# Direct weight loads by subject id, routing split into rank and weigh phases, and accumulation and output add split by PSUM bank across all engines

A Trainium2 kernel in raw Bass, reviewed for correctness before it was run.

## The reference

~~~python
import numpy as np
import jax
import jax.numpy as jnp
def _softmax(x, axis=-1):
    return jax.nn.softmax(x, axis=axis)
def _gelu(x):
    return jax.nn.gelu(x, approximate=True)
def _silu(x):
    return jax.nn.silu(x)
def _sigmoid(x):
    return jax.nn.sigmoid(x)
def _layernorm(x, axis=-1, eps=1e-05):
    m = jnp.mean(x, axis=axis, keepdims=True)
    v = jnp.var(x, axis=axis, keepdims=True)
    return (x - m) / jnp.sqrt(v + eps)
def _scatter_add(tgt, idx, src, axis=0):
    return tgt.at[idx].add(src)
def _segment_sum(src, seg, n):
    return jax.ops.segment_sum(src, seg, n)
kernel_name = 'mk_adaln_ffn_d1_seqx_r8_664633'
def setup_inputs(seed: int=0):
    np.random.seed(seed)
    _w = jnp.asarray
    def _rec_inputs():
        import jax
        import jax.numpy as jnp
        _rk = jax.random.key(seed)
        x = -7.109e-05 + 0.9999 * jax.random.normal(jax.random.fold_in(_rk, 1), (64, 32, 512), jnp.float32)
        _lenS = 32 - jax.random.randint(jax.random.fold_in(_rk, 7), (64,), 0, max(1, 32 // 4) + 1, jnp.int32)
        _lenS2 = 32 - jax.random.randint(jax.random.fold_in(_rk, 8), (64,), 0, max(1, 32 // 4) + 1, jnp.int32)
        itok_B_0_30 = jax.random.randint(jax.random.fold_in(_rk, 11), (64,), 0, 31, jnp.int32)
        return (x, itok_B_0_30)
    x, itok_B_0_30 = _rec_inputs()
    def _L0_cond_setup():
        import jax, jax.numpy as jnp
        import numpy as np
        B, C, D, T, S = (64, 32, 32, 512, 32)
        key = jax.random.key(seed)
        k1, k2, k3 = jax.random.split(key, 3)
        x = jax.random.normal(k1, (B, C, T), dtype=jnp.float32)
        subjects = jax.random.randint(k2, (B,), 0, S, dtype=jnp.int64)
        weights = jax.random.normal(k3, (S, C, D), dtype=jnp.float32) * (1.0 / np.sqrt(C))
        return {'x': x, 'subjects': subjects, 'weights': weights}
    _L0_cond_all = _L0_cond_setup()
    _L0_cond_in = {k: v for k, v in _L0_cond_all.items() if k in ('weights',)}
    del _L0_cond_all
    def _L0_ffn_setup():
        import jax, jax.numpy as jnp
        import numpy as np
        RANKS = (8, 16, 32, 64)
        TOPK = 1
        SCALING = 1.0 / 4
        key = jax.random.key(seed)
        ks = jax.random.split(key, 7)
        D_IN, D_OUT, MAX_R, N_RANKS = (512, 512, 64, len(RANKS))
        B_, S_ = (4, 256)
        return {'hidden_states': jax.random.normal(ks[0], (B_, S_, D_IN), jnp.float32), 'W': jax.random.normal(ks[1], (D_OUT, D_IN), jnp.float32) * 0.02, 'b': jax.random.normal(ks[2], (D_OUT,), jnp.float32) * 0.02, 'A': jax.random.normal(ks[3], (MAX_R, D_IN), jnp.float32) * 0.02, 'B': jnp.zeros((D_OUT, MAX_R), jnp.float32) + jax.random.normal(ks[4], (D_OUT, MAX_R), jnp.float32) * 0.02, 'gate_w': jax.random.normal(ks[5], (N_RANKS, D_IN), jnp.float32) * 0.02, 'gate_b': jax.random.normal(ks[6], (N_RANKS,), jnp.float32) * 0.02}
    _L0_ffn_all = _L0_ffn_setup()
    _L0_ffn_in = {k: v for k, v in _L0_ffn_all.items() if k in ('W', 'b', 'A', 'B', 'gate_w', 'gate_b')}
    del _L0_ffn_all
    return {'x': x, 'itok_B_0_30': itok_B_0_30, 'L0_cond_weights': _L0_cond_in['weights'], 'L0_ffn_W': _L0_ffn_in['W'], 'L0_ffn_b': _L0_ffn_in['b'], 'L0_ffn_A': _L0_ffn_in['A'], 'L0_ffn_B': _L0_ffn_in['B'], 'L0_ffn_gate_w': _L0_ffn_in['gate_w'], 'L0_ffn_gate_b': _L0_ffn_in['gate_b']}
def reference(x, itok_B_0_30, L0_cond_weights, L0_ffn_W, L0_ffn_b, L0_ffn_A, L0_ffn_B, L0_ffn_gate_w, L0_ffn_gate_b):
    import jax
    import jax.numpy as jnp
    def _L0_cond_ref(x, subjects, weights):
        import jax, jax.numpy as jnp
        import numpy as np
        B, C, D, T, S = (64, 32, 32, 512, 32)
        w = weights[subjects]
        return jnp.einsum('bct,bcd->bdt', x, w)
    def _L0_ffn_ref(hidden_states, W, b, A, B, gate_w, gate_b):
        import jax, jax.numpy as jnp
        import numpy as np
        RANKS = (8, 16, 32, 64)
        TOPK = 1
        SCALING = 1.0 / 4
        bsz, seq, d_in = hidden_states.shape
        out = jnp.einsum('bsd,od->bso', hidden_states, W) + b
        x = hidden_states.reshape(-1, d_in)
        scores = x @ gate_w.T + gate_b
        probs = jax.nn.softmax(scores, axis=-1)
        routing_weights, selected = jax.lax.top_k(probs, TOPK)
        routing_weights = routing_weights / jnp.sum(routing_weights, axis=-1, keepdims=True)
        lora_outputs = jnp.stack([x @ A[:r, :].T @ B[:, :r].T for r in RANKS], axis=1)
        sel = jnp.take_along_axis(lora_outputs, selected[:, :, None], axis=1)
        final = jnp.sum(sel * routing_weights[:, :, None], axis=1)
        return out + final.reshape(bsz, seq, -1)
    x = x + _L0_ffn_ref(_L0_cond_ref(x, itok_B_0_30, L0_cond_weights), L0_ffn_W, L0_ffn_b, L0_ffn_A, L0_ffn_B, L0_ffn_gate_w, L0_ffn_gate_b)
    return x
_drawn_inputs = setup_inputs
def setup_inputs(seed=0):
    import zlib
    import numpy as np
    out = dict(_drawn_inputs(seed))
    spreads = {}
    factors = {'L0_ffn_b': 3.188, 'L0_ffn_gate_b': 27.801}
    for name, (base, spread) in spreads.items():
        noise = np.random.default_rng([zlib.crc32(name.encode()), seed]).standard_normal(out[name].shape)
        drawn = base * np.exp(spread * noise) if base else spread * noise
        out[name] = jnp.asarray(drawn.astype(out[name].dtype))
    for name, factor in factors.items():
        out[name] = (out[name] * factor).astype(out[name].dtype)
    return out
~~~

## The kernel before

This version passed the check below.

~~~python
import concourse.bass as bass
from concourse import mybir
from contextlib import ExitStack
def kernel_body(
    nc: bass.Bass,
    x: bass.AP,
    subject: bass.AP,
    cond_w: bass.AP,
    wag: bass.AP,
    lora_bt: bass.AP,
    lin_b: bass.AP,
    gate_b: bass.AP,
    out: bass.AP,
):
    f32 = mybir.dt.float32
    f32r = mybir.dt.float32r
    i32 = mybir.dt.int32
    ALU = mybir.AluOpType
    ACT = mybir.ActivationFunctionType
    AX = mybir.AxisListType
    P = 128
    NB, C, T = x.shape
    QB = P // C
    NG = NB // QB
    KT = T // P
    R = lora_bt.shape[0]
    NR = gate_b.shape[1]
    RANKS = (8, 16, 32, 64)
    COLS = T + R + NR
    HALF = T // 2
    BANK = 512
    TAIL = COLS - HALF
    UN = 4
    LAST = NG // UN - 1
    x_rows = x.rearrange("b c t -> (b c) t")
    out_rows = out.rearrange("b c t -> (b c) t")
    w_rows = cond_w.rearrange("s c d -> (s c) d")
    ctx = ExitStack()
    with ctx:
        def sb(name, shape, dt=f32):
            return ctx.enter_context(nc.sbuf_tensor(name, shape, dt))
        def pb(name, shape):
            return ctx.enter_context(nc.psum_tensor(name, shape, f32))
        def sem(name):
            return ctx.enter_context(nc.semaphore(name))
        x_sb = [sb(f"x_sb{i}", [P, T]) for i in range(UN)]
        out_sb = [sb(f"out_sb{i}", [P, T]) for i in range(2)]
        ids = sb("ids", [P, NG], i32)
        chan = sb("chan", [P, 1], i32)
        chan_f = sb("chan_f", [P, 1])
        rows = sb("rows", [P, NG], i32)
        w_gat = [sb(f"w_gat{i}", [P, C]) for i in range(UN)]
        w_bd = [sb(f"w_bd{i}", [P, P]) for i in range(UN)]
        wag_raw = sb("wag_raw", [P, KT, COLS])
        wag_hi = sb("wag_hi", [P, KT, COLS], f32r)
        wag_lo = sb("wag_lo", [P, KT, COLS], f32r)
        bt_raw = sb("bt_raw", [P, T])
        bt_hi = sb("bt_hi", [P, T], f32r)
        bt_lo = sb("bt_lo", [P, T], f32r)
        bias_raw = sb("bias_raw", [P, T])
        bias_hi = sb("bias_hi", [P, T])
        gate_bias = sb("gate_bias", [P, NR])
        ident = sb("ident", [P, P])
        block_no = sb("block_no", [P, R])
        order = sb("order", [P, NR])
        h_hi = [sb(f"h_hi{i}", [P, T], f32r) for i in range(2)]
        h_lo = [sb(f"h_lo{i}", [P, T], f32r) for i in range(2)]
        score = sb("score", [P, NR])
        top = sb("top", [P, 1])
        shifted = [sb(f"shifted{i}", [P, NR]) for i in range(2)]
        picked = sb("picked", [P, NR])
        first = sb("first", [P, 1])
        expd = [sb(f"expd{i}", [P, NR]) for i in range(2)]
        expsum = [sb(f"expsum{i}", [P, 1]) for i in range(2)]
        inv_sum = sb("inv_sum", [P, 1])
        prob = sb("prob", [P, NR])
        prob_top = sb("prob_top", [P, 1])
        inv_top = sb("inv_top", [P, 1])
        mask = sb("mask", [P, R])
        u_raw = sb("u_raw", [P, R])
        u_sel = [sb(f"u_sel{i}", [P, 2 * R]) for i in range(2)]
        u_hilo = sb("u_hilo", [P, P], f32r)
        u_one = sb("u_one", [P, P], f32r)
        h_ps = [pb(f"h_ps{i}", [P, T]) for i in range(2)]
        acc = [pb(f"acc{i}", [P, 2 * BANK]) for i in range(2)]
        u_ps = pb("u_ps", [P, BANK])
        Y0 = BANK - HALF
        U0 = Y0 + T
        S0 = U0 + R
        ids_in = sem("ids_in")
        wag_in = [sem(f"wag_in{k}") for k in range(KT)]
        bt_in = sem("bt_in")
        bias_in = sem("bias_in")
        gate_in = sem("gate_in")
        x_in = [sem(f"x_in{i}") for i in range(UN)]
        stored = [sem(f"stored{i}") for i in range(2)]
        gathered = [sem(f"gathered{i}") for i in range(UN)]
        chan_made = sem("chan_made")
        rows_made = sem("rows_made")
        zeroed = sem("zeroed")
        w_ready = sem("w_ready")
        const_made = sem("const_made")
        u_one_made = sem("u_one_made")
        bt_zeroed = sem("bt_zeroed")
        wag_hi_made = sem("wag_hi_made")
        wag_lo_made = sem("wag_lo_made")
        bt_hi_made = sem("bt_hi_made")
        bt_lo_made = sem("bt_lo_made")
        mixed = sem("mixed")
        h_hi_made = sem("h_hi_made")
        h_lo_made = sem("h_lo_made")
        main_done = sem("main_done")
        shift_made = sem("shift_made")
        exp_done = sem("exp_done")
        route_step = sem("route_step")
        u_sel_made = sem("u_sel_made")
        u_turned = sem("u_turned")
        u_copied = sem("u_copied")
        y_ready = sem("y_ready")
        added = sem("added")
        def at(n, r):
            return n + r // UN, r % UN
        def count(n, r):
            return n * UN + r
        block = ctx.enter_context(nc.Block())
        @block.sync
        def _(sp):
            def load_x(n, r):
                sp.dma_start(x_sb[r][:, :], x_rows[bass.ds(count(n, r) * P, P), :]).then_inc(x_in[r], 16)
            for q in range(QB):
                sp.dma_start(ids[q * C:(q + 1) * C, :], subject[q:q + 1, :].to_broadcast([C, NG])).then_inc(ids_in, 16)
            load_x(0, 0)
            for k in range(KT):
                sp.dma_start(wag_raw[:, k, :], wag[k * P:(k + 1) * P, :]).then_inc(wag_in[k], 16)
            load_x(0, 1)
            sp.dma_start(gate_bias[:, :], gate_b.to_broadcast([P, NR])).then_inc(gate_in, 16)
            sp.dma_start(bt_raw[0:R, :], lora_bt[:, :]).then_inc(bt_in, 16)
            sp.dma_start(bt_raw[R:2 * R, :], lora_bt[:, :]).then_inc(bt_in, 16)
            sp.dma_start(bias_raw[64:65, :], lin_b[:, :]).then_inc(bias_in, 16)
            sp.dma_start(bias_raw[96:97, :], lin_b[:, :]).then_inc(bias_in, 16)
            load_x(0, 2)
            load_x(0, 3)
            def store(n, r):
                sp.wait_ge(added, count(n, r) + 1)
                sp.dma_start(out_rows[bass.ds(count(n, r) * P, P), :], out_sb[r % 2][:, :]).then_inc(stored[r % 2], 16)
            with sp.Fori(0, LAST) as n:
                for r in range(UN):
                    store(n, r)
                    load_x(n + 1, r)
            for r in range(UN):
                store(NG // UN - 1, r)
            for i in range(2):
                sp.wait_ge(stored[i], 16 * NG // 2)
        @block.gpsimd
        def _(pool):
            for q in range(QB):
                pool.iota(chan[q * C:(q + 1) * C, :], pattern=[[0, 1]], base=0, channel_multiplier=1).then_inc(chan_made, 1)
            pool.wait_ge(chan_made, QB)
            pool.memset(ident[:, :], 0.0).then_inc(const_made, 1)
            pool.wait_ge(const_made, 1)
            pool.affine_select(out=ident[:, :], in_=ident[:, :], compare_op=ALU.not_equal, fill=1.0,
                               base=0, pattern=[[-1, P]], channel_multiplier=1).then_inc(const_made, 1)
            pool.wait_ge(const_made, 2)
            def gather(g):
                pool.indirect_dma_start(w_gat[g % UN][:, :], None, w_rows,
                                        bass.IndirectOffsetOnAxis(ap=rows[:, g:g + 1], axis=0)).then_inc(gathered[g % UN], 16)
            pool.wait_ge(rows_made, 1)
            for g in range(NG):
                if g >= UN:
                    pool.wait_ge(w_ready, QB * (g - UN + 1))
                gather(g)
        @block.scalar
        def _(act):
            def spread(n, r, reused):
                act.wait_ge(gathered[r], 16 * (n + 1))
                if reused:
                    act.wait_ge(mixed, count(n, r) - UN + 1)
                for q in range(QB):
                    s = slice(q * C, (q + 1) * C)
                    act.activation(w_bd[r][s, s], w_gat[r][s, :], ACT.Copy).then_inc(w_ready, 1)
            for k in range(KT):
                act.wait_ge(wag_in[k], 16)
                act.activation(wag_hi[:, k, :], wag_raw[:, k, :], ACT.Copy).then_inc(wag_hi_made, 1)
            def h_high(n, r, reused):
                act.wait_ge(mixed, count(n, r) + 1)
                if reused:
                    act.wait_ge(main_done, count(n, r) - 1)
                act.activation(h_hi[r % 2][:, :], h_ps[r % 2][:, :], ACT.Copy).then_inc(h_hi_made, 1)
            def exps(n, r):
                act.wait_ge(shift_made, count(n, r) + 1)
                act.activation(expd[r % 2][:, :], shifted[r % 2][:, :], ACT.Exp,
                               accum_out=expsum[r % 2][:, :]).then_inc(exp_done, 1)
            def u_out(n, r, reused):
                act.wait_ge(u_turned, count(n, r) + 1)
                if reused:
                    act.wait_ge(y_ready, count(n, r))
                act.activation(u_hilo[:, :], u_ps[:, 0:P], ACT.Copy).then_inc(u_copied, 1)
                act.activation(u_one[0:R, :], u_ps[0:R, 0:P], ACT.Copy).then_inc(u_copied, 1)
            act.wait_ge(zeroed, UN)
            spread(0, 0, False)
            spread(0, 1, False)
            h_high(0, 0, False)
            h_high(0, 1, False)
            act.wait_ge(bt_in, 32)
            act.activation(bt_hi[:, :], bt_raw[:, :], ACT.Copy).then_inc(bt_hi_made, 1)
            act.wait_ge(bias_in, 32)
            act.wait_ge(bt_zeroed, 1)
            act.activation(bt_lo[64:65, :], bias_raw[64:65, :], ACT.Copy).then_inc(bt_hi_made, 1)
            act.activation(bias_hi[96:97, :].bitcast(f32r), bias_raw[96:97, :], ACT.Copy).then_inc(bt_hi_made, 1)
            def slot(n, r, wbd_reused, u_reused):
                spread(*at(n, r + 1), wbd_reused)
                exps(*at(n, r - 1))
                h_high(*at(n, r + 1), True)
                u_out(*at(n, r - 1), u_reused)
            slot(0, 1, False, False)
            slot(0, 2, False, True)
            with act.Fori(0, LAST) as n:
                for r in range(3, 3 + UN):
                    slot(n, r, True, True)
            for r in (UN - 2, UN - 1):
                exps(LAST, r)
                u_out(LAST, r, True)
        @block.tensor
        def _(pe):
            def mix(n, r, reused):
                pe.wait_ge(x_in[r], 16 * (n + 1))
                pe.wait_ge(w_ready, QB * (count(n, r) + 1))
                if reused:
                    pe.wait_ge(h_lo_made, count(n, r) - 1)
                for k in range(KT):
                    mm = pe.matmul(h_ps[r % 2][:, k * P:(k + 1) * P], x_sb[r][:, k * P:(k + 1) * P], w_bd[r][:, :],
                                   start=True, stop=True)
                mm.then_inc(mixed, 1)
            def product(r, k, h, w, first_, last_):
                y = acc[r % 2]
                hk = h[r % 2][:, k * P:(k + 1) * P]
                pe.matmul(y[:, Y0:BANK], hk, w[:, k, 0:HALF], start=first_, stop=last_)
                return pe.matmul(y[:, BANK:BANK + TAIL], hk, w[:, k, HALF:COLS], start=first_, stop=last_)
            def main_high(n, r, reused, fresh):
                pe.wait_ge(h_hi_made, count(n, r) + 1)
                if reused:
                    pe.wait_ge(added, count(n, r) - 1)
                for k in range(KT):
                    if fresh:
                        pe.wait_ge(wag_hi_made, k + 1)
                    product(r, k, h_hi, wag_hi, k == 0, False)
                for k in range(KT):
                    if fresh:
                        pe.wait_ge(wag_lo_made, k + 1)
                    product(r, k, h_hi, wag_lo, False, False)
            def main_low(n, r):
                pe.wait_ge(h_lo_made, count(n, r) + 1)
                for k in range(KT):
                    mm = product(r, k, h_lo, wag_hi, False, k == KT - 1)
                mm.then_inc(main_done, 1)
            def turn(n, r, reused):
                pe.wait_ge(u_sel_made, count(n, r) + 1)
                if reused:
                    pe.wait_ge(u_copied, 2 * count(n, r))
                pe.transpose(u_ps[:, 0:P], u_sel[r % 2][:, :], ident[:, :]).then_inc(u_turned, 1)
            def lora(n, r):
                pe.wait_ge(u_copied, 2 * count(n, r) + 2)
                y = acc[r % 2]
                for u, b in ((u_hilo, bt_hi), (u_one, bt_lo)):
                    pe.matmul(y[:, Y0:BANK], u[:, :], b[:, 0:HALF], start=False, stop=False, skip_group_check=True)
                    mm = pe.matmul(y[:, BANK:BANK + HALF], u[:, :], b[:, HALF:T], start=False, stop=False,
                                   skip_group_check=True)
                mm.then_inc(y_ready, 1)
            mix(0, 0, False)
            mix(0, 1, False)
            main_high(0, 0, False, True)
            main_low(0, 0)
            pe.wait_ge(const_made, 2)
            pe.wait_ge(bt_hi_made, 3)
            pe.wait_ge(bt_lo_made, 2)
            def slot(n, r, acc_reused, u_reused):
                mix(*at(n, r + 1), True)
                main_high(*at(n, r), acc_reused, False)
                turn(*at(n, r - 1), u_reused)
                main_low(*at(n, r))
                lora(*at(n, r - 1))
            slot(0, 1, False, False)
            slot(0, 2, True, True)
            with pe.Fori(0, LAST) as n:
                for r in range(3, 3 + UN):
                    slot(n, r, True, True)
            main_high(LAST, UN - 1, True, False)
            turn(LAST, UN - 2, True)
            main_low(LAST, UN - 1)
            lora(LAST, UN - 2)
            turn(LAST, UN - 1, True)
            lora(LAST, UN - 1)
        @block.vector
        def _(dve):
            dve.wait_ge(ids_in, 16 * QB)
            dve.wait_ge(chan_made, QB)
            dve.tensor_copy(chan_f[:, :], chan[:, :]).then_inc(chan_made, 1)
            dve.wait_ge(chan_made, QB + 1)
            dve.tensor_scalar(rows[:, :], ids[:, :], float(C), chan_f[:, 0:1], ALU.mult, ALU.add).then_inc(rows_made, 1)
            for i in range(UN):
                dve.memset(w_bd[i][:, :], 0.0).then_inc(zeroed, 1)
            start = 0
            for j, end in enumerate(RANKS):
                dve.memset(block_no[:, start:end], float(NR - j)).then_inc(u_one_made, 1)
                dve.memset(order[:, j:j + 1], float(NR - j)).then_inc(u_one_made, 1)
                start = end
            dve.memset(u_one[64:96, :].bitcast(f32), 0.0).then_inc(u_one_made, 1)
            dve.memset(u_one[96:128, :].bitcast(f32), 0.0).then_inc(u_one_made, 1)
            dve.wait_ge(u_one_made, 2 * NR + 2)
            dve.memset(u_one[64:65, :].bitcast(f32), 1.0).then_inc(u_one_made, 1)
            dve.memset(u_one[96:97, :].bitcast(f32), 1.0).then_inc(u_one_made, 1)
            dve.memset(bt_lo[64:128, :].bitcast(f32), 0.0).then_inc(bt_zeroed, 1)
            for k in range(KT):
                dve.wait_ge(wag_hi_made, k + 1)
                dve.tensor_tensor(wag_lo[:, k, :], wag_raw[:, k, :], wag_hi[:, k, :].bitcast(f32),
                                  ALU.subtract).then_inc(wag_lo_made, 1)
            def h_low(n, r, reused):
                dve.wait_ge(h_hi_made, count(n, r) + 1)
                if reused:
                    dve.wait_ge(main_done, count(n, r) - 1)
                dve.tensor_tensor(h_lo[r % 2][:, :], h_ps[r % 2][:, :], h_hi[r % 2][:, :].bitcast(f32),
                                  ALU.subtract).then_inc(h_lo_made, 1)
            ROUTE_STEPS = 11
            def route(n, r):
                done = count(n, r) * ROUTE_STEPS
                a = acc[r % 2]
                dve.wait_ge(main_done, count(n, r) + 1)
                dve.tensor_tensor(score[:, :], a[:, S0:S0 + NR], gate_bias[:, :], ALU.add).then_inc(route_step, 1)
                dve.wait_ge(route_step, done + 1)
                dve.tensor_reduce(top[:, :], score[:, :], AX.X, ALU.max).then_inc(route_step, 1)
                dve.wait_ge(route_step, done + 2)
                dve.tensor_scalar(shifted[r % 2][:, :], score[:, :], top[:, 0:1], None,
                                  ALU.subtract).then_inc(shift_made, 1)
                dve.wait_ge(shift_made, count(n, r) + 1)
                dve.scalar_tensor_tensor(out=picked[:, :], in0=shifted[r % 2][:, :], scalar=0.0, in1=order[:, :],
                                         op0=ALU.is_ge, op1=ALU.mult).then_inc(route_step, 1)
                dve.wait_ge(route_step, done + 3)
                dve.tensor_reduce(first[:, :], picked[:, :], AX.X, ALU.max).then_inc(route_step, 1)
                dve.wait_ge(exp_done, count(n, r) + 1)
                dve.reciprocal(inv_sum[:, :], expsum[r % 2][:, :]).then_inc(route_step, 1)
                dve.wait_ge(route_step, done + 5)
                dve.tensor_scalar(prob[:, :], expd[r % 2][:, :], inv_sum[:, 0:1], None, ALU.mult).then_inc(route_step, 1)
                dve.wait_ge(route_step, done + 6)
                dve.tensor_reduce(prob_top[:, :], prob[:, :], AX.X, ALU.max).then_inc(route_step, 1)
                dve.wait_ge(route_step, done + 7)
                dve.reciprocal(inv_top[:, :], prob_top[:, :]).then_inc(route_step, 1)
                dve.tensor_scalar(mask[:, :], block_no[:, :], first[:, 0:1], prob_top[:, 0:1],
                                  ALU.is_ge, ALU.mult).then_inc(route_step, 1)
                dve.wait_ge(route_step, done + 9)
                dve.scalar_tensor_tensor(out=u_raw[:, :], in0=mask[:, :], scalar=inv_top[:, 0:1],
                                         in1=a[:, U0:U0 + R], op0=ALU.mult, op1=ALU.mult).then_inc(route_step, 1)
                u = u_sel[r % 2]
                dve.wait_ge(route_step, done + 10)
                dve.tensor_copy(u[:, 0:R].bitcast(f32r), u_raw[:, :]).then_inc(route_step, 1)
                dve.wait_ge(route_step, done + 11)
                dve.tensor_tensor(u[:, R:2 * R], u_raw[:, :], u[:, 0:R], ALU.subtract).then_inc(u_sel_made, 1)
            def add(n, r, reused):
                dve.wait_ge(y_ready, count(n, r) + 1)
                if reused:
                    dve.wait_ge(stored[r % 2], (n * (UN // 2) + r // 2) * 16)
                dve.tensor_tensor(out_sb[r % 2][:, :], acc[r % 2][:, Y0:Y0 + T], x_sb[r][:, :],
                                  ALU.add).then_inc(added, 1)
            h_low(0, 0, False)
            h_low(0, 1, False)
            dve.wait_ge(bt_hi_made, 3)
            dve.wait_ge(bt_zeroed, 1)
            dve.tensor_tensor(bt_lo[0:R, :], bt_raw[0:R, :], bt_hi[0:R, :].bitcast(f32), ALU.subtract).then_inc(bt_lo_made, 1)
            dve.tensor_tensor(bt_lo[96:97, :], bias_raw[96:97, :], bias_hi[96:97, :], ALU.subtract).then_inc(bt_lo_made, 1)
            dve.wait_ge(gate_in, 16)
            def slot(n, r, out_reused):
                route(*at(n, r - 1))
                h_low(*at(n, r + 1), True)
                add(*at(n, r - 1), out_reused)
            slot(0, 1, False)
            slot(0, 2, False)
            with dve.Fori(0, LAST) as n:
                for r in range(3, 3 + UN):
                    slot(n, r, True)
            for r in (UN - 2, UN - 1):
                route(LAST, r)
                add(LAST, r, True)
def kernel(x, itok_B_0_30, L0_cond_weights, L0_ffn_W, L0_ffn_b, L0_ffn_A, L0_ffn_B, L0_ffn_gate_w, L0_ffn_gate_b):
    import numpy as _np
    import concourse.bacc as _bacc
    from concourse import mybir as _mybir
    from concourse.bass_utils import run_bass_kernel_spmd as _run
    w, a, g = (_np.asarray(t) for t in (L0_ffn_W, L0_ffn_A, L0_ffn_gate_w))
    laid = {
        "x": _np.asarray(x),
        "subject": _np.asarray(itok_B_0_30).reshape(-1, 4).T,
        "cond_w": _np.asarray(L0_cond_weights),
        "wag": _np.concatenate([w.T, a.T, g.T], axis=1),
        "lora_bt": _np.asarray(L0_ffn_B).T,
        "lin_b": _np.asarray(L0_ffn_b).reshape(1, -1),
        "gate_b": _np.asarray(L0_ffn_gate_b).reshape(1, -1),
    }
    nc = _bacc.Bacc("TRN2", target_bir_lowering=False, num_devices=1)
    arrays, args = {}, []
    for name, t in laid.items():
        t = _np.ascontiguousarray(t)
        arrays[f"in_{name}_dram"] = t
        args.append(nc.dram_tensor(f"in_{name}_dram", t.shape, _mybir.dt.from_np(t.dtype), kind="ExternalInput").ap())
    args.append(nc.dram_tensor("out_0_dram", laid["x"].shape, _mybir.dt.from_np(laid["x"].dtype), kind="ExternalOutput").ap())
    kernel_body(nc, *args)
    r = _run(nc, [arrays], core_ids=[0])
    return r.results[0]["out_0_dram"]
~~~

## The change

The rewrite drops the indirect gather and the ACT spread. SP reads four subject ids into registers and loads each subject's 32x32 block straight into the diagonal of `w_bd`. The main product runs bank by bank with the tail bank (LoRA and gate columns) first, so that `rank` and the exponential can start while PE still works on the head bank. `weigh` finishes the routing one slot later. The LoRA update and the final add are also done per half, so each bank is released earlier.

~~~diff
--- before.py
+++ after.py
@@ -13,9 +13,8 @@
     out: bass.AP,
 ):
     f32 = mybir.dt.float32
     f32r = mybir.dt.float32r
-    i32 = mybir.dt.int32
     ALU = mybir.AluOpType
     ACT = mybir.ActivationFunctionType
     AX = mybir.AxisListType
     P = 128
@@ -24,8 +23,9 @@
     NG = NB // QB
     KT = T // P
     R = lora_bt.shape[0]
     NR = gate_b.shape[1]
+    NS = cond_w.shape[0]
     RANKS = (8, 16, 32, 64)
     COLS = T + R + NR
     HALF = T // 2
     BANK = 512
@@ -33,9 +33,8 @@
     UN = 4
     LAST = NG // UN - 1
     x_rows = x.rearrange("b c t -> (b c) t")
     out_rows = out.rearrange("b c t -> (b c) t")
-    w_rows = cond_w.rearrange("s c d -> (s c) d")
     ctx = ExitStack()
     with ctx:
         def sb(name, shape, dt=f32):
             return ctx.enter_context(nc.sbuf_tensor(name, shape, dt))
@@ -44,13 +43,8 @@
         def sem(name):
             return ctx.enter_context(nc.semaphore(name))
         x_sb = [sb(f"x_sb{i}", [P, T]) for i in range(UN)]
         out_sb = [sb(f"out_sb{i}", [P, T]) for i in range(2)]
-        ids = sb("ids", [P, NG], i32)
-        chan = sb("chan", [P, 1], i32)
-        chan_f = sb("chan_f", [P, 1])
-        rows = sb("rows", [P, NG], i32)
-        w_gat = [sb(f"w_gat{i}", [P, C]) for i in range(UN)]
         w_bd = [sb(f"w_bd{i}", [P, P]) for i in range(UN)]
         wag_raw = sb("wag_raw", [P, KT, COLS])
         wag_hi = sb("wag_hi", [P, KT, COLS], f32r)
         wag_lo = sb("wag_lo", [P, KT, COLS], f32r)
@@ -75,9 +69,10 @@
         inv_sum = sb("inv_sum", [P, 1])
         prob = sb("prob", [P, NR])
         prob_top = sb("prob_top", [P, 1])
         inv_top = sb("inv_top", [P, 1])
-        mask = sb("mask", [P, R])
+        weight = sb("weight", [P, 1])
+        mask = [sb(f"mask{i}", [P, R]) for i in range(2)]
         u_raw = sb("u_raw", [P, R])
         u_sel = [sb(f"u_sel{i}", [P, 2 * R]) for i in range(2)]
         u_hilo = sb("u_hilo", [P, P], f32r)
         u_one = sb("u_one", [P, P], f32r)
@@ -86,20 +81,16 @@
         u_ps = pb("u_ps", [P, BANK])
         Y0 = BANK - HALF
         U0 = Y0 + T
         S0 = U0 + R
-        ids_in = sem("ids_in")
         wag_in = [sem(f"wag_in{k}") for k in range(KT)]
         bt_in = sem("bt_in")
         bias_in = sem("bias_in")
         gate_in = sem("gate_in")
         x_in = [sem(f"x_in{i}") for i in range(UN)]
         stored = [sem(f"stored{i}") for i in range(2)]
-        gathered = [sem(f"gathered{i}") for i in range(UN)]
-        chan_made = sem("chan_made")
-        rows_made = sem("rows_made")
+        w_in = [sem(f"w_in{i}") for i in range(UN)]
         zeroed = sem("zeroed")
-        w_ready = sem("w_ready")
         const_made = sem("const_made")
         u_one_made = sem("u_one_made")
         bt_zeroed = sem("bt_zeroed")
         wag_hi_made = sem("wag_hi_made")
@@ -108,12 +99,14 @@
         bt_lo_made = sem("bt_lo_made")
         mixed = sem("mixed")
         h_hi_made = sem("h_hi_made")
         h_lo_made = sem("h_lo_made")
+        tail_done = sem("tail_done")
         main_done = sem("main_done")
         shift_made = sem("shift_made")
         exp_done = sem("exp_done")
-        route_step = sem("route_step")
+        rank_step = sem("rank_step")
+        weigh_step = sem("weigh_step")
         u_sel_made = sem("u_sel_made")
         u_turned = sem("u_turned")
         u_copied = sem("u_copied")
         y_ready = sem("y_ready")
@@ -126,59 +119,52 @@
         @block.sync
         def _(sp):
             def load_x(n, r):
                 sp.dma_start(x_sb[r][:, :], x_rows[bass.ds(count(n, r) * P, P), :]).then_inc(x_in[r], 16)
-            for q in range(QB):
-                sp.dma_start(ids[q * C:(q + 1) * C, :], subject[q:q + 1, :].to_broadcast([C, NG])).then_inc(ids_in, 16)
+            def load_w(n, r):
+                _, subjects = nc.values_load_multi_w_load_instructions(
+                    subject[bass.ds(count(n, r), 1), :], engines=[mybir.EngineType.SP], min_val=0, max_val=NS - 1)
+                for q in range(QB):
+                    s = slice(q * C, (q + 1) * C)
+                    sp.dma_start(w_bd[r][s, s], cond_w[bass.ds(subjects[q], 1), :, :].rearrange("a c d -> (a c) d"))\
+                      .then_inc(w_in[r], 16)
+            def store(n, r):
+                sp.wait_ge(added, 2 * count(n, r) + 2)
+                sp.dma_start(out_rows[bass.ds(count(n, r) * P, P), :], out_sb[r % 2][:, :]).then_inc(stored[r % 2], 16)
             load_x(0, 0)
+            sp.wait_ge(zeroed, UN)
+            load_w(0, 0)
             for k in range(KT):
                 sp.dma_start(wag_raw[:, k, :], wag[k * P:(k + 1) * P, :]).then_inc(wag_in[k], 16)
             load_x(0, 1)
+            load_w(0, 1)
             sp.dma_start(gate_bias[:, :], gate_b.to_broadcast([P, NR])).then_inc(gate_in, 16)
             sp.dma_start(bt_raw[0:R, :], lora_bt[:, :]).then_inc(bt_in, 16)
             sp.dma_start(bt_raw[R:2 * R, :], lora_bt[:, :]).then_inc(bt_in, 16)
             sp.dma_start(bias_raw[64:65, :], lin_b[:, :]).then_inc(bias_in, 16)
             sp.dma_start(bias_raw[96:97, :], lin_b[:, :]).then_inc(bias_in, 16)
-            load_x(0, 2)
-            load_x(0, 3)
-            def store(n, r):
-                sp.wait_ge(added, count(n, r) + 1)
-                sp.dma_start(out_rows[bass.ds(count(n, r) * P, P), :], out_sb[r % 2][:, :]).then_inc(stored[r % 2], 16)
+            for r in range(2, UN):
+                load_x(0, r)
+                load_w(0, r)
             with sp.Fori(0, LAST) as n:
                 for r in range(UN):
                     store(n, r)
                     load_x(n + 1, r)
+                    load_w(n + 1, r)
             for r in range(UN):
-                store(NG // UN - 1, r)
+                store(LAST, r)
             for i in range(2):
                 sp.wait_ge(stored[i], 16 * NG // 2)
         @block.gpsimd
         def _(pool):
-            for q in range(QB):
-                pool.iota(chan[q * C:(q + 1) * C, :], pattern=[[0, 1]], base=0, channel_multiplier=1).then_inc(chan_made, 1)
-            pool.wait_ge(chan_made, QB)
+            for i in range(UN):
+                pool.memset(w_bd[i][:, :], 0.0).then_inc(zeroed, 1)
             pool.memset(ident[:, :], 0.0).then_inc(const_made, 1)
             pool.wait_ge(const_made, 1)
             pool.affine_select(out=ident[:, :], in_=ident[:, :], compare_op=ALU.not_equal, fill=1.0,
                                base=0, pattern=[[-1, P]], channel_multiplier=1).then_inc(const_made, 1)
-            pool.wait_ge(const_made, 2)
-            def gather(g):
-                pool.indirect_dma_start(w_gat[g % UN][:, :], None, w_rows,
-                                        bass.IndirectOffsetOnAxis(ap=rows[:, g:g + 1], axis=0)).then_inc(gathered[g % UN], 16)
-            pool.wait_ge(rows_made, 1)
-            for g in range(NG):
-                if g >= UN:
-                    pool.wait_ge(w_ready, QB * (g - UN + 1))
-                gather(g)
         @block.scalar
         def _(act):
-            def spread(n, r, reused):
-                act.wait_ge(gathered[r], 16 * (n + 1))
-                if reused:
-                    act.wait_ge(mixed, count(n, r) - UN + 1)
-                for q in range(QB):
-                    s = slice(q * C, (q + 1) * C)
-                    act.activation(w_bd[r][s, s], w_gat[r][s, :], ACT.Copy).then_inc(w_ready, 1)
             for k in range(KT):
                 act.wait_ge(wag_in[k], 16)
                 act.activation(wag_hi[:, k, :], wag_raw[:, k, :], ACT.Copy).then_inc(wag_hi_made, 1)
             def h_high(n, r, reused):
@@ -192,114 +178,109 @@
                                accum_out=expsum[r % 2][:, :]).then_inc(exp_done, 1)
             def u_out(n, r, reused):
                 act.wait_ge(u_turned, count(n, r) + 1)
                 if reused:
-                    act.wait_ge(y_ready, count(n, r))
+                    act.wait_ge(y_ready, 2 * count(n, r))
                 act.activation(u_hilo[:, :], u_ps[:, 0:P], ACT.Copy).then_inc(u_copied, 1)
                 act.activation(u_one[0:R, :], u_ps[0:R, 0:P], ACT.Copy).then_inc(u_copied, 1)
-            act.wait_ge(zeroed, UN)
-            spread(0, 0, False)
-            spread(0, 1, False)
             h_high(0, 0, False)
             h_high(0, 1, False)
+            exps(0, 0)
             act.wait_ge(bt_in, 32)
             act.activation(bt_hi[:, :], bt_raw[:, :], ACT.Copy).then_inc(bt_hi_made, 1)
             act.wait_ge(bias_in, 32)
             act.wait_ge(bt_zeroed, 1)
             act.activation(bt_lo[64:65, :], bias_raw[64:65, :], ACT.Copy).then_inc(bt_hi_made, 1)
             act.activation(bias_hi[96:97, :].bitcast(f32r), bias_raw[96:97, :], ACT.Copy).then_inc(bt_hi_made, 1)
-            def slot(n, r, wbd_reused, u_reused):
-                spread(*at(n, r + 1), wbd_reused)
-                exps(*at(n, r - 1))
+            def slot(n, r, u_reused):
                 h_high(*at(n, r + 1), True)
                 u_out(*at(n, r - 1), u_reused)
-            slot(0, 1, False, False)
-            slot(0, 2, False, True)
+                exps(*at(n, r))
+            slot(0, 1, False)
+            slot(0, 2, True)
             with act.Fori(0, LAST) as n:
                 for r in range(3, 3 + UN):
-                    slot(n, r, True, True)
-            for r in (UN - 2, UN - 1):
-                exps(LAST, r)
-                u_out(LAST, r, True)
+                    slot(n, r, True)
+            u_out(LAST, UN - 2, True)
+            exps(LAST, UN - 1)
+            u_out(LAST, UN - 1, True)
         @block.tensor
         def _(pe):
             def mix(n, r, reused):
                 pe.wait_ge(x_in[r], 16 * (n + 1))
-                pe.wait_ge(w_ready, QB * (count(n, r) + 1))
+                pe.wait_ge(w_in[r], 16 * QB * (n + 1))
                 if reused:
                     pe.wait_ge(h_lo_made, count(n, r) - 1)
                 for k in range(KT):
                     mm = pe.matmul(h_ps[r % 2][:, k * P:(k + 1) * P], x_sb[r][:, k * P:(k + 1) * P], w_bd[r][:, :],
                                    start=True, stop=True)
                 mm.then_inc(mixed, 1)
-            def product(r, k, h, w, first_, last_):
-                y = acc[r % 2]
-                hk = h[r % 2][:, k * P:(k + 1) * P]
-                pe.matmul(y[:, Y0:BANK], hk, w[:, k, 0:HALF], start=first_, stop=last_)
-                return pe.matmul(y[:, BANK:BANK + TAIL], hk, w[:, k, HALF:COLS], start=first_, stop=last_)
-            def main_high(n, r, reused, fresh):
+            BANKS = {"tail": (slice(BANK, BANK + TAIL), slice(HALF, COLS)),
+                     "head": (slice(Y0, BANK), slice(0, HALF))}
+            def product(r, bank, h, w, first, last, made=None):
+                to, cols = BANKS[bank]
+                for k in range(KT):
+                    if made is not None:
+                        pe.wait_ge(made, k + 1)
+                    mm = pe.matmul(acc[r % 2][:, to], h[r % 2][:, k * P:(k + 1) * P], w[:, k, cols],
+                                   start=first and k == 0, stop=last and k == KT - 1)
+                return mm
+            def main_tail(n, r, reused, fresh):
                 pe.wait_ge(h_hi_made, count(n, r) + 1)
                 if reused:
-                    pe.wait_ge(added, count(n, r) - 1)
-                for k in range(KT):
-                    if fresh:
-                        pe.wait_ge(wag_hi_made, k + 1)
-                    product(r, k, h_hi, wag_hi, k == 0, False)
-                for k in range(KT):
-                    if fresh:
-                        pe.wait_ge(wag_lo_made, k + 1)
-                    product(r, k, h_hi, wag_lo, False, False)
-            def main_low(n, r):
+                    pe.wait_ge(added, 2 * count(n, r) - 3)
+                product(r, "tail", h_hi, wag_hi, True, False, wag_hi_made if fresh else None)
+                product(r, "tail", h_hi, wag_lo, False, False, wag_lo_made if fresh else None)
                 pe.wait_ge(h_lo_made, count(n, r) + 1)
-                for k in range(KT):
-                    mm = product(r, k, h_lo, wag_hi, False, k == KT - 1)
-                mm.then_inc(main_done, 1)
+                product(r, "tail", h_lo, wag_hi, False, True).then_inc(tail_done, 1)
+            def main_head_high(n, r, reused):
+                if reused:
+                    pe.wait_ge(added, 2 * count(n, r) - 2)
+                product(r, "head", h_hi, wag_hi, True, False)
+            def main_head_rest(n, r):
+                product(r, "head", h_hi, wag_lo, False, False)
+                product(r, "head", h_lo, wag_hi, False, True).then_inc(main_done, 1)
             def turn(n, r, reused):
                 pe.wait_ge(u_sel_made, count(n, r) + 1)
                 if reused:
                     pe.wait_ge(u_copied, 2 * count(n, r))
                 pe.transpose(u_ps[:, 0:P], u_sel[r % 2][:, :], ident[:, :]).then_inc(u_turned, 1)
             def lora(n, r):
                 pe.wait_ge(u_copied, 2 * count(n, r) + 2)
-                y = acc[r % 2]
-                for u, b in ((u_hilo, bt_hi), (u_one, bt_lo)):
-                    pe.matmul(y[:, Y0:BANK], u[:, :], b[:, 0:HALF], start=False, stop=False, skip_group_check=True)
-                    mm = pe.matmul(y[:, BANK:BANK + HALF], u[:, :], b[:, HALF:T], start=False, stop=False,
-                                   skip_group_check=True)
-                mm.then_inc(y_ready, 1)
+                for to, cols in ((slice(BANK, BANK + HALF), slice(HALF, T)), (slice(Y0, BANK), slice(0, HALF))):
+                    for u, b in ((u_hilo, bt_hi), (u_one, bt_lo)):
+                        mm = pe.matmul(acc[r % 2][:, to], u[:, :], b[:, cols], start=False, stop=False,
+                                       skip_group_check=True)
+                    mm.then_inc(y_ready, 1)
             mix(0, 0, False)
             mix(0, 1, False)
-            main_high(0, 0, False, True)
-            main_low(0, 0)
+            main_tail(0, 0, False, True)
+            main_head_high(0, 0, False)
+            main_head_rest(0, 0)
             pe.wait_ge(const_made, 2)
             pe.wait_ge(bt_hi_made, 3)
             pe.wait_ge(bt_lo_made, 2)
             def slot(n, r, acc_reused, u_reused):
                 mix(*at(n, r + 1), True)
-                main_high(*at(n, r), acc_reused, False)
+                main_tail(*at(n, r), acc_reused, False)
+                main_head_high(*at(n, r), acc_reused)
                 turn(*at(n, r - 1), u_reused)
-                main_low(*at(n, r))
+                main_head_rest(*at(n, r))
                 lora(*at(n, r - 1))
             slot(0, 1, False, False)
             slot(0, 2, True, True)
             with pe.Fori(0, LAST) as n:
                 for r in range(3, 3 + UN):
                     slot(n, r, True, True)
-            main_high(LAST, UN - 1, True, False)
+            main_tail(LAST, UN - 1, True, False)
+            main_head_high(LAST, UN - 1, True)
             turn(LAST, UN - 2, True)
-            main_low(LAST, UN - 1)
+            main_head_rest(LAST, UN - 1)
             lora(LAST, UN - 2)
             turn(LAST, UN - 1, True)
             lora(LAST, UN - 1)
         @block.vector
         def _(dve):
-            dve.wait_ge(ids_in, 16 * QB)
-            dve.wait_ge(chan_made, QB)
-            dve.tensor_copy(chan_f[:, :], chan[:, :]).then_inc(chan_made, 1)
-            dve.wait_ge(chan_made, QB + 1)
-            dve.tensor_scalar(rows[:, :], ids[:, :], float(C), chan_f[:, 0:1], ALU.mult, ALU.add).then_inc(rows_made, 1)
-            for i in range(UN):
-                dve.memset(w_bd[i][:, :], 0.0).then_inc(zeroed, 1)
             start = 0
             for j, end in enumerate(RANKS):
                 dve.memset(block_no[:, start:end], float(NR - j)).then_inc(u_one_made, 1)
                 dve.memset(order[:, j:j + 1], float(NR - j)).then_inc(u_one_made, 1)
@@ -319,76 +300,89 @@
                 if reused:
                     dve.wait_ge(main_done, count(n, r) - 1)
                 dve.tensor_tensor(h_lo[r % 2][:, :], h_ps[r % 2][:, :], h_hi[r % 2][:, :].bitcast(f32),
                                   ALU.subtract).then_inc(h_lo_made, 1)
-            ROUTE_STEPS = 11
-            def route(n, r):
-                done = count(n, r) * ROUTE_STEPS
-                a = acc[r % 2]
-                dve.wait_ge(main_done, count(n, r) + 1)
-                dve.tensor_tensor(score[:, :], a[:, S0:S0 + NR], gate_bias[:, :], ALU.add).then_inc(route_step, 1)
-                dve.wait_ge(route_step, done + 1)
-                dve.tensor_reduce(top[:, :], score[:, :], AX.X, ALU.max).then_inc(route_step, 1)
-                dve.wait_ge(route_step, done + 2)
+            RANK_STEPS = 5
+            def rank(n, r):
+                done = count(n, r) * RANK_STEPS
+                dve.wait_ge(tail_done, count(n, r) + 1)
+                dve.tensor_tensor(score[:, :], acc[r % 2][:, S0:S0 + NR], gate_bias[:, :],
+                                  ALU.add).then_inc(rank_step, 1)
+                dve.wait_ge(rank_step, done + 1)
+                dve.tensor_reduce(top[:, :], score[:, :], AX.X, ALU.max).then_inc(rank_step, 1)
+                dve.wait_ge(rank_step, done + 2)
                 dve.tensor_scalar(shifted[r % 2][:, :], score[:, :], top[:, 0:1], None,
                                   ALU.subtract).then_inc(shift_made, 1)
                 dve.wait_ge(shift_made, count(n, r) + 1)
                 dve.scalar_tensor_tensor(out=picked[:, :], in0=shifted[r % 2][:, :], scalar=0.0, in1=order[:, :],
-                                         op0=ALU.is_ge, op1=ALU.mult).then_inc(route_step, 1)
-                dve.wait_ge(route_step, done + 3)
-                dve.tensor_reduce(first[:, :], picked[:, :], AX.X, ALU.max).then_inc(route_step, 1)
+                                         op0=ALU.is_ge, op1=ALU.mult).then_inc(rank_step, 1)
+                dve.wait_ge(rank_step, done + 3)
+                dve.tensor_reduce(first[:, :], picked[:, :], AX.X, ALU.max).then_inc(rank_step, 1)
+                dve.wait_ge(rank_step, done + 4)
+                dve.tensor_scalar(mask[r % 2][:, :], block_no[:, :], first[:, 0:1], None,
+                                  ALU.is_ge).then_inc(rank_step, 1)
+            WEIGH_STEPS = 7
+            def weigh(n, r):
+                done = count(n, r) * WEIGH_STEPS
+                u_ps_rows = acc[r % 2][:, U0:U0 + R]
+                u = u_sel[r % 2]
                 dve.wait_ge(exp_done, count(n, r) + 1)
-                dve.reciprocal(inv_sum[:, :], expsum[r % 2][:, :]).then_inc(route_step, 1)
-                dve.wait_ge(route_step, done + 5)
-                dve.tensor_scalar(prob[:, :], expd[r % 2][:, :], inv_sum[:, 0:1], None, ALU.mult).then_inc(route_step, 1)
-                dve.wait_ge(route_step, done + 6)
-                dve.tensor_reduce(prob_top[:, :], prob[:, :], AX.X, ALU.max).then_inc(route_step, 1)
-                dve.wait_ge(route_step, done + 7)
-                dve.reciprocal(inv_top[:, :], prob_top[:, :]).then_inc(route_step, 1)
-                dve.tensor_scalar(mask[:, :], block_no[:, :], first[:, 0:1], prob_top[:, 0:1],
-                                  ALU.is_ge, ALU.mult).then_inc(route_step, 1)
-                dve.wait_ge(route_step, done + 9)
-                dve.scalar_tensor_tensor(out=u_raw[:, :], in0=mask[:, :], scalar=inv_top[:, 0:1],
-                                         in1=a[:, U0:U0 + R], op0=ALU.mult, op1=ALU.mult).then_inc(route_step, 1)
-                u = u_sel[r % 2]
-                dve.wait_ge(route_step, done + 10)
-                dve.tensor_copy(u[:, 0:R].bitcast(f32r), u_raw[:, :]).then_inc(route_step, 1)
-                dve.wait_ge(route_step, done + 11)
+                dve.reciprocal(inv_sum[:, :], expsum[r % 2][:, :]).then_inc(weigh_step, 1)
+                dve.wait_ge(weigh_step, done + 1)
+                dve.tensor_scalar(prob[:, :], expd[r % 2][:, :], inv_sum[:, 0:1], None, ALU.mult).then_inc(weigh_step, 1)
+                dve.wait_ge(weigh_step, done + 2)
+                dve.tensor_reduce(prob_top[:, :], prob[:, :], AX.X, ALU.max).then_inc(weigh_step, 1)
+                dve.wait_ge(weigh_step, done + 3)
+                dve.reciprocal(inv_top[:, :], prob_top[:, :]).then_inc(weigh_step, 1)
+                dve.wait_ge(weigh_step, done + 4)
+                dve.tensor_scalar(weight[:, :], prob_top[:, :], inv_top[:, 0:1], None, ALU.mult).then_inc(weigh_step, 1)
+                dve.wait_ge(weigh_step, done + 5)
+                dve.wait_ge(rank_step, (count(n, r) + 1) * RANK_STEPS)
+                dve.scalar_tensor_tensor(out=u[:, 0:R].bitcast(f32r), in0=mask[r % 2][:, :], scalar=weight[:, 0:1],
+                                         in1=u_ps_rows, op0=ALU.mult, op1=ALU.mult).then_inc(weigh_step, 1)
+                dve.scalar_tensor_tensor(out=u_raw[:, :], in0=mask[r % 2][:, :], scalar=weight[:, 0:1],
+                                         in1=u_ps_rows, op0=ALU.mult, op1=ALU.mult).then_inc(weigh_step, 1)
+                dve.wait_ge(weigh_step, done + 7)
                 dve.tensor_tensor(u[:, R:2 * R], u_raw[:, :], u[:, 0:R], ALU.subtract).then_inc(u_sel_made, 1)
             def add(n, r, reused):
-                dve.wait_ge(y_ready, count(n, r) + 1)
                 if reused:
                     dve.wait_ge(stored[r % 2], (n * (UN // 2) + r // 2) * 16)
-                dve.tensor_tensor(out_sb[r % 2][:, :], acc[r % 2][:, Y0:Y0 + T], x_sb[r][:, :],
-                                  ALU.add).then_inc(added, 1)
+                for half, cols in ((1, slice(HALF, T)), (2, slice(0, HALF))):
+                    dve.wait_ge(y_ready, 2 * count(n, r) + half)
+                    dve.tensor_tensor(out_sb[r % 2][:, cols], acc[r % 2][:, Y0 + cols.start:Y0 + cols.stop],
+                                      x_sb[r][:, cols], ALU.add).then_inc(added, 1)
             h_low(0, 0, False)
             h_low(0, 1, False)
             dve.wait_ge(bt_hi_made, 3)
             dve.wait_ge(bt_zeroed, 1)
             dve.tensor_tensor(bt_lo[0:R, :], bt_raw[0:R, :], bt_hi[0:R, :].bitcast(f32), ALU.subtract).then_inc(bt_lo_made, 1)
             dve.tensor_tensor(bt_lo[96:97, :], bias_raw[96:97, :], bias_hi[96:97, :], ALU.subtract).then_inc(bt_lo_made, 1)
             dve.wait_ge(gate_in, 16)
+            rank(0, 0)
             def slot(n, r, out_reused):
-                route(*at(n, r - 1))
+                weigh(*at(n, r - 1))
                 h_low(*at(n, r + 1), True)
+                rank(*at(n, r))
                 add(*at(n, r - 1), out_reused)
             slot(0, 1, False)
             slot(0, 2, False)
             with dve.Fori(0, LAST) as n:
                 for r in range(3, 3 + UN):
                     slot(n, r, True)
-            for r in (UN - 2, UN - 1):
-                route(LAST, r)
-                add(LAST, r, True)
+            weigh(LAST, UN - 2)
+            rank(LAST, UN - 1)
+            weigh(LAST, UN - 1)
+            add(LAST, UN - 2, True)
+            add(LAST, UN - 1, True)
 def kernel(x, itok_B_0_30, L0_cond_weights, L0_ffn_W, L0_ffn_b, L0_ffn_A, L0_ffn_B, L0_ffn_gate_w, L0_ffn_gate_b):
     import numpy as _np
     import concourse.bacc as _bacc
     from concourse import mybir as _mybir
     from concourse.bass_utils import run_bass_kernel_spmd as _run
     w, a, g = (_np.asarray(t) for t in (L0_ffn_W, L0_ffn_A, L0_ffn_gate_w))
     laid = {
         "x": _np.asarray(x),
-        "subject": _np.asarray(itok_B_0_30).reshape(-1, 4).T,
+        "subject": _np.asarray(itok_B_0_30).reshape(-1, 4),
         "cond_w": _np.asarray(L0_cond_weights),
         "wag": _np.concatenate([w.T, a.T, g.T], axis=1),
         "lora_bt": _np.asarray(L0_ffn_B).T,
         "lin_b": _np.asarray(L0_ffn_b).reshape(1, -1),
~~~

## The check

The check is the build for the chip, then a run in the instruction-level simulator with its race detector on. The run must end, and the outputs must be finite and agree with the reference within bounds. The ways it can end:

A. it passes
B. a data race: two accesses to the same memory (SBUF, PSUM or DRAM) that nothing orders, a PSUM bank conflict among them
C. a semaphore race: a wait that different increments can meet, or an increment or clear that is not ordered with a wait and can change what the wait sees
D. deadlock or hang: instructions wait on each other for ever, whether the build finds the cycle, the simulator stops, or the run times out
E. NaN or inf turns up in an output or on the way
F. wrong values: finite, but they differ from the reference by more than the check allows
G. a read of memory that was never written or still holds another tile's data, or an access out of bounds
H. the build refuses the kernel: no space, an operand or instruction that the hardware rules do not allow, or a check of the builder such as low-precision accumulation
I. the chip stops the program with an error

## The review, before the run

**Startup order across ACT and DVE (least trust).** The exponential of item 0 has moved into ACT's prologue: `h_high(0, 0, False)`, `h_high(0, 1, False)`, `exps(0, 0)`, and only then `act.wait_ge(bt_in, 32)` and the three activations that increment `bt_hi_made`.

- `exps(0, 0)` begins with `act.wait_ge(shift_made, count(n, r) + 1)`, which is `shift_made >= 1`. The only increment of `shift_made` is in `rank` on DVE.
- DVE's prologue runs `h_low(0, 0)`, `h_low(0, 1)`, then `dve.wait_ge(bt_hi_made, 3)`. The two `bt_lo` subtracts, `dve.wait_ge(gate_in, 16)` and `rank(0, 0)` come after it.
- All three `bt_hi_made` increments sit on ACT behind `exps(0, 0)`: `bt_hi`, the `bt_lo[64:65]` copy and `bias_hi`. Nothing else raises that semaphore.

ACT therefore holds at `shift_made` = 0 needing 1, and DVE holds at `bt_hi_made` = 0 needing 3. Each wait can be met only by an instruction behind the other wait in an in-order stream.

PE finishes `main_tail(0, 0)` and both head parts. Those need only `h_hi_made`, `h_lo_made` and the `wag` semaphores, all produced before the cycle. It then stops at `pe.wait_ge(bt_hi_made, 3)`. SP issues its prologue loads and stops in `store(0, 0)` at `added >= 2`. No engine can break the cycle.

The earlier version did not have this. There the first `exps` was inside `slot(0, 1)`, after the bias and `bt` work, and DVE's `route` also came after its `bt_hi_made` wait.

**Steady state, supposing the prologue were passed.**
- Tail bank reuse: `added >= 2*count - 3` equals the first half-add of item count-2, `2*(count-2) + 1`. That add reads columns 512..768, the tail bank. Safe.
- Head bank reuse: `added >= 2*count - 2` is the second half-add. Safe.
- `y_ready` rises twice per item, tail then head. `add` waits `2*count + 1` for columns 256..512 and `2*count + 2` for 0..256. `u_out` waits `2*count`, which covers both LoRA halves of the previous item.
- `rank` and `weigh` read the tail bank while PE writes the head bank. The PSUM page of the Trainium skill makes bank and quadrant the collision unit, so these do not meet. `lora` on the same item follows `u_sel_made`, hence follows `weigh`'s reads.
- `start` is raised once per bank (`first and k == 0`), and each bank has its own group. LoRA accumulates on columns already written.
- `main_done` now comes after tail and head, so it still guards `h_hi` and `h_lo`.
- `rank_step` rises 5 per item (score, top, picked, first, mask) and `weigh_step` 7. The waits match, and the two unordered `scalar_tensor_tensor` writes go to different tensors.
- `expd`, `expsum`, `shifted`, `mask` and `u_sel` alternate by parity. Their last readers are observed by DVE before reuse.
- The last slots (`weigh(14)`, `rank(15)`, `weigh(15)`, two adds) match PE and ACT order.

**Weight loads.** `zeroed >= 4` orders Pool's memsets before the block DMAs. Four DMAs of 16 give `16 * QB * (n + 1)` on `w_in[r]`. The refill of `w_bd[r]` follows `added` of the same item, which follows its `mix`. Ids are 0..30 and the bound is 31. `subject` is now [16, 4], so row g holds the ids of group g. A register load straight from a DRAM access pattern with a loop-dependent row is the one builder question left open.

**Numerics.** `weight = prob_top * inv_top` is about 1, as in the reference. The hi/lo split of `u` keeps its meaning, because the same product is written once as f32r and once as f32.

Chances: A 3%, B 2%, C 1%, D 88%, E 0.5%, F 0.5%, G 1%, H 3.5%, I 0.5%.

Forecast: D

## The result

The version deadlocked.

~~~text
DeadlockException: Deadlock detected!
simulate(): machine quiescent with 8 timeline(s) still parked — deadlock:
  core 0 I-1258: parked on SemWait { wait: SyncWait { sync_type: semaphore, id: 123, ant_name: Some("bt_hi_made"), wait_mode: sem_ge_imm, wait_value: Some(3), wait_reg: None }, receive_overhead_ns: 11 }
  core 0 I-1717: parked on SemWait { wait: SyncWait { sync_type: semaphore, id: 96, ant_name: Some("barrier_Pool_Activation_PE_DVE_SP_gather"), wait_mode: sem_ge_imm, wait_value: Some(4), wait_reg: None }, receive_overhead_ns: 8 }
  core 0 I-1752: parked on SemWait { wait: SyncWait { sync_type: semaphore, id: 138, ant_name: Some("added"), wait_mode: sem_ge_reg, wait_value: None, wait_reg: Some("SP_tmp_317") }, receive_overhead_ns: 0 }
  core 0 I-705: parked on DeviceAcquire { device: Engine { engine: Activation, component: WAIT_STAGE }, role: OTHER, parts: DeviceParts { mask: 65535, mode: 0 } }
  core 0 I-705: parked on SemWait { wait: SyncWait { sync_type: semaphore, id: 130, ant_name: Some("shift_made"), wait_mode: sem_ge_imm, wait_value: Some(1), wait_reg: None }, receive_overhead_ns: 8 }
  core 0 I-707: parked on DeviceAcquire { device: Engine { engine: Activation, component: WAIT_STAGE }, role: OTHER, parts: DeviceParts { mask: 65535, mode: 0 } }
  core 0 I-709: parked on DeviceAcquire { device: Engine { engine: Activation, component: WAIT_STAGE }, role: OTHER, parts: DeviceParts { mask: 65535, mode: 0 } }
  core 0 I-864: parked on SemWait { wait: SyncWait { sync_type: semaphore, id: 123, ant_name: Some("bt_hi_made"), wait_mode: sem_ge_imm, wait_value: Some(3), wait_reg: None }, receive_overhead_ns: 12 }
  Core 0: DVE waits for ACT, ACT waits for DVE.
  The program has branches, so an instruction said to be still to come may never run.
  Core 0: DVE is stuck at I-1258 (EventSemaphore, just before kernel.py:357): bt_hi_made (Sem123) is 0 and must be >= 3. ACT I-707 (Activation, kernel.py:189) would add 1, but comes 1 instruction after I-705, where ACT is stuck; 2 more instructions would add to it.
  Core 0: ACT is stuck at I-705 (Activation, kernel.py:177): shift_made (Sem130) is 0 and must be >= 1. DVE I-1267 (TensorScalarPtr, kernel.py:313) would add 1, but comes 6 instructions after I-1258, where DVE is stuck; 7 more instructions would add to it.
  Core 0: PL is stuck at I-1717 (EventSemaphore, just after kernel.py:163): barrier_Pool_Activation_PE_DVE_SP_gather (Sem96) is 0 and must be >= 4. SP I-1714 (Drain, just after kernel.py:132) would add 1, but comes 107 instructions after I-1752, where SP is stuck; 3 more instructions would add to it.
[cut]
~~~

## The repair

A later version passed the same check. Against the failing version:

~~~diff
--- before.py
+++ after.py
@@ -184,13 +184,13 @@
                 act.activation(u_one[0:R, :], u_ps[0:R, 0:P], ACT.Copy).then_inc(u_copied, 1)
             h_high(0, 0, False)
             h_high(0, 1, False)
-            exps(0, 0)
             act.wait_ge(bt_in, 32)
             act.activation(bt_hi[:, :], bt_raw[:, :], ACT.Copy).then_inc(bt_hi_made, 1)
             act.wait_ge(bias_in, 32)
             act.wait_ge(bt_zeroed, 1)
             act.activation(bt_lo[64:65, :], bias_raw[64:65, :], ACT.Copy).then_inc(bt_hi_made, 1)
             act.activation(bias_hi[96:97, :].bitcast(f32r), bias_raw[96:97, :], ACT.Copy).then_inc(bt_hi_made, 1)
+            exps(0, 0)
             def slot(n, r, u_reused):
                 h_high(*at(n, r + 1), True)
                 u_out(*at(n, r - 1), u_reused)
~~~

## Which parts matter

Each of these was run through the same check:

- only the part of the repair at lines 187 to 187 (from `exps(0, 0)`) of the failing version: deadlocked, as before
- only the part of the repair at lines 194 to 194 (from `def slot(n, r, u_reused):`) of the failing version: deadlocked, as before

## Why

The fault is the place of one call in ACT's prologue, set against the order of DVE's prologue.

On ACT the code order is `h_high(0, 0, False)`, `h_high(0, 1, False)`, `exps(0, 0)`, and after that the three activations ending in `.then_inc(bt_hi_made, 1)`. The call begins with `act.wait_ge(shift_made, count(n, r) + 1)`, which for item 0 is `shift_made >= 1`.

On DVE the code order is `h_low(0, 0, False)`, `h_low(0, 1, False)`, `dve.wait_ge(bt_hi_made, 3)`, the two `bt_lo` subtracts, `dve.wait_ge(gate_in, 16)`, then `rank(0, 0)`. `shift_made` rises only inside `rank`.

So the `bt_hi_made` increments stand behind ACT's wait, and the first `shift_made` increment stands behind DVE's wait. DVE needs 3 and has 0; ACT needs 1 and has 0. Both streams run in order, so neither count can move.

The tool reports exactly this. DVE is stuck at I-1258 with `bt_hi_made` 0. I-707 would add to it but comes one instruction after I-705, where ACT is stuck, and two more would follow. ACT is stuck at I-705 with `shift_made` 0. I-1267 would add to it but comes six instructions after I-1258.

The parked entries of the other three engines follow from the cycle:
- I-864 waits for `bt_hi_made >= 3`. Only PE and DVE have that wait, and DVE's is I-1258, so this one is PE's `pe.wait_ge(bt_hi_made, 3)`.
- SP waits on `added`, which DVE raises only in `add`, well after its stop. Since `added` was never raised, this is SP's first `store`, for `n` = 0 and `r` = 0.
- Pool has finished its work and waits at the closing barrier.

The repair moves `exps(0, 0)` below the three activations. After its two `h_high` calls, which the failing run passed, ACT needs only `bt_in`, `bias_in` and `bt_zeroed` to bring `bt_hi_made` to 3. The first two come from SP loads issued before its first `store`, and the third from a DVE memset placed before DVE's wait. DVE then passes, reaches `rank(0, 0)`, and raises `shift_made` to 1 for ACT. This cures the cycle rather than hiding it. With DVE's order as it is, it gives up no overlap: `rank(0, 0)` stands behind the `bt_hi_made` wait, so this exponential could not have run earlier.

The runs of parts show that both halves are needed. With only the insertion, the early call stays and the same cycle stands. With only the deletion, item 0 gets no exponential. By the code, ACT then holds in `u_out(0, 0)` of its first slot at `u_turned >= 1`, with its next `exps` later in that slot. PE holds in `turn(0, 0)` at `u_sel_made >= 1`. DVE holds in `weigh(0, 0)` at `exp_done >= 1`, which only an ACT `exps` can raise. That is a second cycle, through three engines. The text of those two runs is not shown, so the account of both rests on the code.

The direct weight loads, the bank-by-bank product, the halved `add` and the step counts have no part in the fault; the repair leaves all of them unchanged. Moving `rank(0, 0)` and its `gate_in` wait ahead of `dve.wait_ge(bt_hi_made, 3)` should also break the cycle, since `tail_done` for item 0 comes before PE's `bt_hi_made` wait. That is not run.

## On a chip

Yes: the cycle lies in the program's own semaphore waits, and ACT and DVE queues are strict FIFO, so a chip would stall at the same two waits until the execute times out. This rests on the code and on the Trainium skill, "Debugging Trainium Hangs", which lists unsatisfiable semaphore waits as a cause of hangs; no chip run is shown.

## The review in hindsight

The review was right in both letter and cause. The deciding step was to write out the two prologues in code order and ask, for each wait, who raises it: "All three `bt_hi_made` increments sit on ACT behind `exps(0, 0)`", against `rank(0, 0)` standing behind DVE's `bt_hi_made` wait. It put real values on both sides, 0 needing 1 and 0 needing 3, and the tool printed the same numbers.

It also placed PE at `pe.wait_ge(bt_hi_made, 3)` and SP at its first `store`, which agrees with the parked list. The comparison with the earlier version, where the first `exps` came after the bias work, pointed at the order the repair restores.

The builder question it left open, a register load from a DRAM row chosen by the loop, is answered in part: this version built and SP reached its loop. The steady-state claims could not be tested by a run that stopped in the prologue. The repaired version passes with those lines unchanged, which supports them.

## What to carry to other kernels

When a change moves a stage earlier in one engine's prologue, list the waits and increments of every engine's prologue in code order and check that the waits form no cycle, whether through two engines or through more. A steady loop with matching counts says nothing about the first pass. When undoing such a move, move the call and do not just delete it: here deleting alone deadlocked too, because later waits count on that item's increment.
